# A change to a kernel

A Trainium2 kernel in raw Bass. Each change is traced through the code before it is run; then its result is given, and at the end why.

## The inputs

From the reference program:

~~~python
kernel_name = 'mk_gnn_resnorm_d4_gnn_r8_03eb74'
~~~

The reference program's inputs, by name, type and shape:

~~~text
x: float32 [1250, 1024]
src: int32 [21250]
dst: int32 [21250]
edge_type_8: int32 [21250]
L0_gnn_W: float32 [1024, 1024]
L0_gnn_b: float32 [1024]
L1_gnn_W_self0: float32 [1024, 1024]
L1_gnn_W_neigh0: float32 [1024, 1024]
L1_gnn_b0: float32 [1024]
L1_gnn_W_self1: float32 [1024, 1024]
L1_gnn_W_neigh1: float32 [1024, 1024]
L1_gnn_b1: float32 [1024]
L2_gnn_rms_w: float32 [1024]
L2_gnn_W_down: float32 [1024, 256]
L2_gnn_Wl: float32 [256, 256]
L2_gnn_Wr: float32 [256, 256]
L2_gnn_att: float32 [4, 64]
L2_gnn_W_up: float32 [256, 1024]
L3_gnn_weight: float32 [8, 1024, 1024]
L3_gnn_root: float32 [1024, 1024]
L3_gnn_bias: float32 [1024]
L3_gnn_w_gate: float32 [2048, 1024]
L3_gnn_b_gate: float32 [1024]
~~~

## The kernel

This version passes the check below. Parts that the changes do not touch are left out, as marked.

~~~python
from contextlib import ExitStack
import concourse.bass as bass
from concourse import mybir
F32 = mybir.dt.float32
F32R = mybir.dt.float32r
F16 = mybir.dt.float16
I32 = mybir.dt.int32
ALU = mybir.AluOpType
ACT = mybir.ActivationFunctionType
AX = mybir.AxisListType
N = 1250
D = 1024
NT = 10
EP = 125
# ... lines 15 to 20 stand in the diff
LN_EPS = 1e-5
RMS_EPS = 1e-6
NEG = -3.0e38
XS = 1024.0
KB = 1024
BASE = 16512
class Sem:
# ... lines 28 to 30 left out
class Queue:
    def __init__(self):
        self.items = []
        self.seen = {}
    def wait(self, tok):
        sem, v = tok
        if v > self.seen.get(sem, 0):
            self.seen[sem] = v
            self.items.append(lambda e: e.wait_ge(sem.h, v))
    def put(self, fn, deps, sem, k):
        last = {}
        for s, v in deps:
            last[s] = max(v, last.get(s, 0))
        for t in last.items():
            self.wait(t)
        if sem is None:
            self.items.append(fn)
            return None
        sem.n += k
        self.items.append(lambda e: fn(e).then_inc(sem.h, k))
        return (sem, sem.n)
    def run(self, e):
        for f in self.items:
            f(e)
def program(nc, x, src, dst, ety, w0, b0, ws0, wn0, bb0, ws1, wn1, bb1, rmsw, wdown, wl, wr, att, wup,
            wrel, root, bias, wgate, bgate, out):
    ctx = ExitStack()
    with ctx:
        def sem(name):
            return Sem(ctx.enter_context(nc.semaphore(name)))
        def at(name, shape, dt, kb):
            return nc.alloc_sbuf_tensor_at(name, shape, dt, offset=BASE + int(kb * KB))
        def dram(name, shape):
            return nc.dram_tensor(name, shape, F32, kind="Internal").ap()
        T0 = [dram(f"T0_{i}", (TPAD, N)) for i in range(3)]
        TR = dram("TR", (RPAD, N))
# ... lines 67 to 73 stand in the diff
        XR = dram("XR", (N, 256))
        PE, DV, AC, PL, SP = Queue(), Queue(), Queue(), Queue(), Queue()
        P, V, A, G = sem("P"), sem("V"), sem("A"), sem("G")
        dmas = []
        def dsem(name):
            s = sem(name)
            dmas.append(s)
            return s
        def pe(fn, *deps):
            return PE.put(fn, deps, P, 1)
        def dv(fn, *deps, chain=True):
            if chain:
                DV.wait((V, V.n))
            return DV.put(fn, deps, V, 1)
        def ac(fn, *deps):
            return AC.put(fn, deps, A, 1)
        def pl(fn, *deps):
            return PL.put(fn, deps, G, 1)
        def dma(q, s, o, i, *deps, scattered=False):
            return q.put(lambda e: e.dma_start(o, i, allow_slow_non_contiguous=scattered), deps, s, 16)
        def barrier(also=()):
            for q in (PE, DV, AC, SP):
                for s in (P, V, A, *bar_dmas, *also):
                    q.wait((s, s.n))
        banks = [ctx.enter_context(nc.psum_tensor(f"ps{i}", [128, 512], F32)) for i in range(8)]
        free = [[] for _ in range(8)]
        turn = [0]
        def bank(n=8):
            b = turn[0] % n
            turn[0] += 1
            return b, banks[b]
        def mm(b, ap, pairs, *deps):
            for t in (*free[b], *deps):
                PE.wait(t)
            n = len(pairs)
            for q, (l, r) in enumerate(pairs):
                f = (lambda e, l=l, r=r, q=q: e.matmul(ap, l, r, start=(q == 0), stop=(q == n - 1)))
                tok = PE.put(f, (), P if q == n - 1 else None, 1)
            return tok
        ident = at("ident", [128, 128], F32, 0)
# ... lines 114 to 116 left out
        bc = at("bc", [128, D], F32, 6)
# ... lines 118 to 126 left out
        onesr = at("onesr", [128, 2], F32R, 20.5625)
        deg = at("deg", [128, 10], F32, 20.625)
        dis = at("dis", [128, 10], F32, 20.6875)
        t10 = at("t10", [128, 2, 10], F32, 20.75)
        dinv = at("dinv", [128, 10], F32, 20.875)
        st = at("st", [128, 3, 2, 6], F32, 20.9375)
        mv = at("mv", [128, 3, 12], F32, 21.125)
# ... lines 134 to 142 stand in the diff
        g1 = pl(lambda e: e.memset(lmask[:, :], 1.0))
        pl(lambda e: e.affine_select(out=ident[:, :], in_=ident[:, :], compare_op=ALU.not_equal, fill=1.0, base=0,
                                     pattern=[[-1, 128]], channel_multiplier=1), g0)
        pl(lambda e: e.affine_select(out=lmask[:, :], in_=lmask[:, :], compare_op=ALU.is_gt, fill=0.0, base=0,
# ... lines 147 to 153 stand in the diff
            t_e = dma(SP, s_e, ei[:, n, :], a.rearrange("(p t) -> p t", t=ET))
        s_z0 = dsem("s_z0")
        for t in T0:
            t_z0 = dma(SP, s_z0, t.rearrange("(p a) (b f) -> p (a b) f", p=128, f=625),
                       zero[:, None, :].broadcast_to([128, 20, 625]), g_zero)
        s_w0 = dsem("s_w0")
        wnat = at("wnat", [128, 8, D], F32, O + 120)
        t_w0 = dma(SP, s_w0, wnat[:, :, :], w0.rearrange("(k p) n -> p k n", p=128))
        s_bc = dsem("s_bc")
# ... lines 163 to 168 stand in the diff
        dv(lambda e: e.scalar_tensor_tensor(out=key[:, 1, :], in0=ef[:, 2, :], scalar=float(N), in1=ef[:, 0, :],
                                            op0=ALU.mult, op1=ALU.add))
        t_key = dv(lambda e: e.scalar_tensor_tensor(out=key[:, 1, :], in0=key[:, 1, :], scalar=float(N),
                                                    in1=ef[:, 1, :], op0=ALU.mult, op1=ALU.add))
        t_adr = {}
        def dedupe(w, t0, n):
            for g in range(t0, t0 + n, 4):
                ts = list(range(g, min(g + 4, t0 + n)))
                b, ps = bank()
                for t in free[b]:
                    PE.wait(t)
                for m, t in enumerate(ts):
                    tok = mm(b, ps[0:EP, 125 * m:125 * m + 125],
                             [(key[:, w, t:t + 1].broadcast_to([EP, EP]), ident[0:EP, 0:EP])], t_key, g_const)
                for m, t in enumerate(ts):
                    pv = ps[0:EP, 125 * m:125 * m + 125]
                    dv(lambda e, pv=pv, t=t: e.tensor_scalar(
                        out=eqj[:, 0, :], in0=pv, scalar1=key[:, w, t:t + 1], scalar2=0.0, op0=ALU.is_equal,
                        op1=ALU.add, accum_out=cnt[:, w, t:t + 1]), tok)
                    last = dv(lambda e, pv=pv, t=t: e.scalar_tensor_tensor(
                        out=eqj[:, 1, :], in0=pv, scalar=key[:, w, t:t + 1], in1=lmask[0:EP, 0:125],
                        op0=ALU.is_equal, op1=ALU.mult, accum_out=dup[:, w, t:t + 1]))
# ... lines 191 to 207 left out
        s_t0 = [dsem(f"s_t0{i}") for i in range(3)]
# ... lines 209 to 216 left out
        s_xin = [dsem(f"s_xin{i}") for i in range(3)]
        s_xin_use = [[], [], []]
        bar_dmas = []
        def transpose_rows(i, tile, dst_t, deps, scale=None, use=None):
            r = ROWS[i]
            for h in range(2):
                b, ps = bank()
                for t in (*free[b], *deps):
                    PE.wait(t)
                for m in range(4):
                    k = 4 * h + m
                    f = (lambda e, k=k, m=m, ps=ps: e.transpose(
                        ps[:, 128 * m:128 * m + r], tile[0:r, 128 * k:128 * k + 128], ident[0:r, 0:r]))
                    tok = PE.put(f, (), P if m == 3 else None, 1)
                pv = ps[:, :].rearrange("p (m c) -> p m c", m=4)[:, :, 0:r]
                if scale is None:
                    free[b] = [ac(lambda e, pv=pv, h=h: e.activation(
                        dst_t[:, 4 * h:4 * h + 4, 128 * i:128 * i + r], pv, ACT.Copy), tok)]
                else:
                    for m in range(4):
                        k = 4 * h + m
                        free[b] = [ac(lambda e, pv=pv, k=k, m=m: e.mul(
                            dst_t[:, k, 128 * i:128 * i + r], pv[:, m, :], scale[:, k:k + 1]), tok)]
            return tok
        PE.wait(g_const)
# ... lines 242 to 245 left out
        for k in range(8):
            for h in range(2):
                b, ps = bank()
                for t in (*free[b], t_w0):
                    PE.wait(t)
# ... lines 251 to 258 left out
        for i in range(NT):
            r = ROWS[i]
            for j in range(2):
# ... lines 262 to 264 left out
                free[b] = [dv(lambda e, i=i, j=j, r=r, ps=ps: e.tensor_tensor(
                    yraw[0:r, i, 512 * j:512 * j + 512], ps[0:r, :], bc[0:r, 512 * j:512 * j + 512], ALU.add),
                    tok, t_b, chain=False)]
        for q in range(5):
            dedupe(1, 34 * q, 34)
        s_z1 = dsem("s_z1")
# ... lines 271 to 273 left out
        s_tr = dsem("s_tr")
        for t in range(ET):
            scatter(s_tr, TR, 1, t, RPAD * N - 1, t_z1, (s_tr, s_tr.n), t_adr[1, t])
        t_tr = (s_tr, s_tr.n)
        s_em = dsem("s_em")
# ... lines 279 to 281 left out
        bar_dmas = [s_w0, s_bc, *s_xin]
        barrier()
        bp = at("bp", [128, NT, N], F32R, O + 120)
        slab = [[at(f"slab{a}{i}", [128, N], F32, O + 5 * (3 * a + i)) for i in range(3)] for a in range(2)]
        s_sl = [[dsem(f"s_sl{a}{i}") for i in range(3)] for a in range(2)]
        used = [[], []]
        for i in range(NT):
            r, a = ROWS[i], i % 2
            toks = [dma(SP, s_sl[a][n], slab[a][n][0:r, :], T0[n][128 * i:128 * i + r, :], t_t0[n], *used[a])
                    for n in range(3)]
            dv(lambda e, a=a, r=r: e.tensor_tensor(slab[a][0][0:r, :], slab[a][0][0:r, :], slab[a][1][0:r, :], ALU.add),
               *toks)
            dv(lambda e, a=a, r=r: e.tensor_tensor(slab[a][0][0:r, :], slab[a][0][0:r, :], slab[a][2][0:r, :], ALU.add))
            dv(lambda e, a=a, r=r, i=i: e.tensor_tensor(
                slab[a][0][0:r, 128 * i:128 * i + r], slab[a][0][0:r, 128 * i:128 * i + r], ident[0:r, 0:r], ALU.add))
            used[a] = [dv(lambda e, a=a, r=r, i=i: e.tensor_copy(bp[0:r, i, :], slab[a][0][0:r, :]))]
        t_bp = used[1][0]
        def degrees(mat, dst, *deps):
            b, ps = bank()
            t0 = dv(lambda e: e.memset(dst[:, :], 1.0))
            for i in range(NT):
                tok = mm(b, ps[0:ROWS[i], 2 * i:2 * i + 2],
                         [(mat[0:ROWS[k], k, 128 * i:128 * i + ROWS[i]], onesr[0:ROWS[k], :]) for k in range(NT)], *deps)
            pv = ps[:, 0:20].rearrange("p (i c) -> p i c", c=2)
            dv(lambda e: e.tensor_copy(dst[:, 0:9], pv[:, 0:9, 0]), tok)
            free[b] = [dv(lambda e: e.tensor_copy(dst[0:98, 9:10], pv[0:98, 9:10, 0]), tok)]
        def rsqrt(y, v, t, deps=()):
            s = ac(lambda e: e.activation(y, v, ACT.Sqrt), (V, V.n), *deps)
            dv(lambda e: e.reciprocal(y, y), s)
            dv(lambda e: e.tensor_tensor(t, v, y, ALU.mult))
# ... lines 312 to 317 stand in the diff
        ylo = at("ylo", [128, NT, D], F32R, O + 80)
        yt = [at(f"yt{i}", [128, D], F32, O + 30 + 4 * i) for i in range(2)]
        for i in range(NT):
            r, a = ROWS[i], i % 2
            t0 = dv(lambda e, i=i, r=r, a=a: e.tensor_scalar(
                out=yt[a][0:r, :], in0=yraw[0:r, i, :], scalar1=dis[0:r, i:i + 1], scalar2=None, op0=ALU.mult))
            t1 = ac(lambda e, i=i, r=r, a=a: e.activation(yhi[0:r, i, :], yt[a][0:r, :], ACT.Copy), t0)
# ... lines 325 to 332 stand in the diff
            r = ROWS[i]
            for h in range(2):
                dv(lambda e, h=h: e.bn_stats(st[0:r, m, h, :], z[0:r, 512 * h:512 * h + 512]), *deps, chain=(h == 0))
            dv(lambda e: e.bn_aggr(mv[0:r, m, 0:2], st[0:r, m, :, :].rearrange("p a b -> p (a b)")))
            dv(lambda e: e.tensor_scalar(out=mv[0:r, m, 2:3], in0=mv[0:r, m, 1:2], scalar1=LN_EPS, scalar2=None,
                                         op0=ALU.add))
            rsqrt(mv[0:r, m, 3:4], mv[0:r, m, 2:3], mv[0:r, m, 4:5])
            return dv(lambda e: e.tensor_scalar(out=o[0:r, :], in0=z[0:r, :], scalar1=mv[0:r, m, 0:1],
                                                scalar2=mv[0:r, m, 3:4], op0=ALU.subtract, op1=ALU.mult))
        used = [[], []]
        for i in range(NT):
            r, a = ROWS[i], i % 2
            t_x = dma(SP, s_xr[a], xres[a][0:r, :], x[128 * i:128 * i + r, :], *used[a])
            for j in range(2):
                b, ps = bank()
                c = slice(512 * j, 512 * j + 512)
                tok = mm(b, ps[0:r, :], [(bp[0:ROWS[k], k, 128 * i:128 * i + r], y[0:ROWS[k], k, c])
                                         for k in range(NT) for y in (yhi, ylo)])
                free[b] = [dv(lambda e, i=i, r=r, a=a, c=c, ps=ps: e.scalar_tensor_tensor(
                    out=zt[a][0:r, c], in0=ps[0:r, :], scalar=dis[0:r, i:i + 1], in1=xres[a][0:r, c],
                    op0=ALU.mult, op1=ALU.add), tok, t_x, *used[a], chain=False)]
            t_n = layer_norm(i, zt[a], zt[a], a)
            t_o = dma(AC, s_xo[a], X1[128 * i:128 * i + r, :], zt[a][0:r, :], t_n)
            t_p = transpose_rows(i, zt[a], xT, [t_n])
            used[a] = [t_n, t_o, t_p]
        bar_dmas = [*s_xr, *s_xo]
        barrier()
        am = at("am", [128, NT, N], F32R, O + 40)
        for k in range(NT):
            rk = ROWS[k]
            for g in range(3):
                b, ps = bank()
                ds = list(range(4 * g, min(4 * g + 4, NT)))
                for t in free[b]:
                    PE.wait(t)
# ... lines 368 to 375 left out
        for k in range(NT):
            rk = ROWS[k]
# ... lines 378 to 383 left out
        barrier()
# ... lines 385 to 388 left out
        s_wb = [dsem(f"s_wb{i}") for i in range(3)]
        s_ho = [dsem(f"s_ho{i}") for i in range(4)]
# ... lines 391 to 398 left out
        def sage(ws, wn, bias_v, dest, relu):
            t_b = dma(SP, s_bc, bc[:, :], bias_v.rearrange("(a n) -> a n", a=1).broadcast_to([128, D]))
            for j in range(2):
                n1, t_n = load_w(wn, j)
                n2, t_s = load_w(ws, j)
                for i in range(NT):
# ... lines 405 to 408 left out
                    t1 = ac(lambda e, i=i, r=r, ps=ps: e.activation(hhi[0:r, i, :], ps[0:r, :], ACT.Copy), tok)
# ... lines 410 to 433 left out
        bar_dmas = [*s_wb, *s_ho, s_bc]
        sage(ws0, wn0, bb0, HD, True)
        barrier()
        lt = [at(f"lt{i}", [128, D], F32, O + 89 + 4 * i) for i in range(4)]
        s_lt = [dsem(f"s_lt{i}") for i in range(4)]
        used = [[], [], [], []]
        for i in range(NT):
            r, a = ROWS[i], i % 4
            t_l = dma(SP, s_lt[a], lt[a][0:r, :], HD[128 * i:128 * i + r, :], *used[a])
            used[a] = [transpose_rows(i, lt[a], xT, [t_l])]
        bar_dmas = [*s_lt]
        barrier()
        bar_dmas = [*s_wb, *s_ho, s_bc]
        sage(ws1, wn1, bb1, ZD, False)
        barrier()
# ... lines 449 to 452 left out
        s_zl = [dsem(f"s_zl{i}") for i in range(3)]
        s_x2 = [dsem(f"s_x2{i}") for i in range(3)]
        used = [[], [], []]
        for i in range(NT):
            r, a = ROWS[i], i % 3
            t0 = dma(SP, s_zl[a], zl[a][0:r, :], ZD[128 * i:128 * i + r, :], *used[a])
            t1 = dma(SP, s_zl[a], xl2[a][0:r, :], X1[128 * i:128 * i + r, :], *used[a])
            dv(lambda e, a=a, r=r: e.tensor_tensor(zl[a][0:r, :], zl[a][0:r, :], xl2[a][0:r, :], ALU.add), t0, t1)
            t_n = layer_norm(i, zl[a], zl[a], a)
            t_o = dma(AC, s_x2[a], X2[128 * i:128 * i + r, :], zl[a][0:r, :], t_n)
# ... lines 463 to 469 left out
            AC.wait(t_rw)
            t_p = transpose_rows(i, xn[a], xT, [t_s], scale=rw)
            used[a] = [t_n, t_s, t_o, t_p]
        bar_dmas = [*s_zl, *s_x2, s_bc]
        barrier()
# ... lines 475 to 483 left out
        s_wd = dsem("s_wd")
# ... lines 485 to 497 left out
        s_xl = dsem("s_xl")
        for i in range(NT):
# ... lines 500 to 506 left out
            t0 = dv(lambda e, i=i, r=r, ps=ps: e.tensor_copy(xrn[0:r, i, :], ps[0:r, 256:512]), chain=False)
# ... lines 508 to 519 left out
        for i0, i1, r in ((0, 9, 128), (9, 10, 98)):
            t_ed = diag_logits(dv, zg, zh, ed, atb, xlx, xrn, i0, i1, r, t_wd)
        s_ed = dsem("s_ed")
# ... lines 523 to 531 left out
        s_g = [dsem(f"s_g{i}") for i in range(2)]
        s_sc = dsem("s_sc")
        t_ee = {}
        used = [[], []]
# ... lines 536 to 541 left out
        for t in range(ET):
            a, m = (t // NB) % 2, t % NB
            for buf, tab, row in ((gl, XL, 0), (gr, XR, 1)):
                tok = PL.put(lambda e, buf=buf, tab=tab, row=row, a=a, m=m, t=t: e.indirect_dma_start(
                    out=buf[a][:, m, :], out_offset=None, in_=tab,
                    in_offset=bass.IndirectOffsetOnAxis(ap=ei[:, row, t:t + 1], axis=0)),
                    (t_xl, *used[a]), s_g[a], 16)
            if m == NB - 1:
# ... lines 550 to 552 left out
                used[a] = [last]
# ... lines 554 to 559 left out
        t_sc = (s_sc, s_sc.n)
        for k in range(NT):
            rk = ROWS[k]
            blk = (lambda k=k, rk=rk: am[0:rk, k, 128 * k:128 * k + rk])
            t_am = dv(lambda e, blk=blk, rk=rk: e.tensor_tensor(blk(), blk().bitcast(F32), ident[0:rk, 0:rk],
                                                                ALU.add), chain=False)
        bar_dmas = [s_wd, s_xl, s_ed, *s_g]
# ... lines 567 to 573 stand in the diff
        gT = at("gT", [128, 2, N], F32, O + 10)
        wu = at("wu", [128, 2, D], F32, O + 20)
        mx = at("mx", [128, 2, 4], F32, O + 28)
        rd = at("rd", [128, 2, 4], F32, O + 28.0625)
        s_eb = [dsem(f"s_eb{i}") for i in range(2)]
        t_wu = dma(SP, s_wd, wu[:, :, :], wup.rearrange("(k p) n -> p k n", p=128))
        t_exp, t_eb, eb_used, t_max = {}, {}, [[], []], {}
        pt_used = [[] for _ in range(NPT)]
        pb_used = [[] for _ in range(6)]
        pturn = [0]
        parts_of, t_sum, t_gn = {}, {}, {}
        def load_logits(i):
            r, a = ROWS[i], i % 2
            t_eb[i] = dma(SP, s_eb[a], eb[a][0:r, :, :], EM[128 * i:128 * i + r, :].rearrange("p (s h) -> p s h", h=4),
                          t_sc, *eb_used[a])
        def maxima(i):
            r, a = ROWS[i], i % 2
            t_max[i] = dv(lambda e: e.tensor_reduce(
                out=mx[0:r, a, :], in_=eb[a][0:r, :, :].rearrange("p s h -> p h s"), axis=AX.X, op=ALU.max, negate=True),
                t_eb[i], *eb_used[a], chain=False)
        def exponentials(i, h):
            r, a, n = ROWS[i], i % 2, (4 * i + h) % 6
# ... lines 596 to 599 left out
        def turn_over(i, h):
            r, s = ROWS[i], (4 * i + h) % 6
            parts_of[i, h] = []
            for g in range(3):
                ks = list(range(4 * g, min(4 * g + 4, NT)))
                b, ps = bank(6)
                for t in (*free[b], t_exp[i, h]):
                    PE.wait(t)
# ... lines 608 to 641 left out
        def turn_back(i):
            r = ROWS[i]
            b, ps = bank(6)
            for t in (*free[b], t_gn[i]):
                PE.wait(t)
# ... lines 647 to 658 left out
        for g, (i, h) in enumerate(heads):
# ... lines 660 to 667 left out
            if g > 0:
                weighted_sum(*heads[g - 1])
            if h == 1 and i > 0:
                normalise(i - 1)
            if h == 3 and i > 0:
                turn_back(i - 1)
        weighted_sum(NT - 1, 3)
# ... lines 675 to 834 stand in the diff
        @block.sync
        def _(e):
            SP.run(e)
        @block.tensor
        def _(e):
            PE.run(e)
        @block.vector
        def _(e):
            DV.run(e)
        @block.scalar
        def _(e):
            AC.run(e)
        @block.gpsimd
        def _(e):
            PL.run(e)
def diag_logits(dv, zg, zh, ed, atb, xlx, xrn, i0, i1, r, dep):
    for i in range(i0, i1):
        dv(lambda e, i=i: e.tensor_tensor(zg[0:r, i, :].rearrange("p (h d) -> p h d", h=4), xlx[0:r, i, :, 0:64],
                                          xrn[0:r, i, :].rearrange("p (h d) -> p h d", h=4), ALU.add), dep)
        dv(lambda e, i=i: e.scalar_tensor_tensor(out=zh[0:r, i, :], in0=zg[0:r, i, :], scalar=0.2, in1=zg[0:r, i, :],
                                                 op0=ALU.mult, op1=ALU.max))
        dv(lambda e, i=i: e.tensor_tensor(zg[0:r, i, :], zh[0:r, i, :], atb[0:r, :], ALU.mult))
        t = dv(lambda e, i=i: e.tensor_reduce(out=ed[0:r, i, :], in_=zg[0:r, i, :].rearrange("p (h d) -> p h d", h=4),
                                              axis=AX.X, op=ALU.add))
    return t
# ... lines 860 to 865 stand in the diff
    from concourse.bass_utils import run_bass_kernel_spmd
# ... lines 867 to 873 stand in the diff
    program(nc, *args)
    r = run_bass_kernel_spmd(nc, [arrays], core_ids=[0])
    return r.results[0]["out_0"]
~~~

## The check

Each version is built for the chip and then run in the instruction-level simulator with its race detector on. The run must end, and the outputs must be finite and agree with the reference within bounds. A version can fail by a data race, a semaphore race, a deadlock, NaN or inf, wrong values, a read of memory that it has not written, or a refusal by the build. The simulator fills memory that was never written with NaN and refuses most reads of bytes that still belong to an earlier tile.

## Change 1, to the kernel above

~~~diff
--- before.py
+++ after.py
@@ -15,6 +15,8 @@
 ET = 170
 NREL = 8
 ROWS = [128] * 9 + [98]
+HW = [640, 610]
+HC = [[(0, 384), (384, 256)], [(0, 384), (384, 226)]]
 CH = [(0, 418), (418, 416), (834, 416)]
 TPAD = 1280
 RPAD = 10240
@@ -67,7 +69,6 @@
         EM = dram("EM", (TPAD, N * 4))
         X1 = dram("X1", (N, D))
         X2 = dram("X2", (N, D))
-        X3 = dram("X3", (N, D))
         HD = dram("HD", (N, D))
         ZD = dram("ZD", (N, D))
         XL = dram("XL", (N, 256))
@@ -134,9 +135,14 @@
         rw = at("rw", [128, 8], F32, 21.3125)
         brel = at("brel", [128, 8], F32, 21.34375)
         bg = at("bg", [128, 8], F32, 21.375)
-        ones16 = at("ones16", [128, 128], F16, 21.4375)
-        O = 21.75
+        ident16 = at("ident16", [128, 128], F16, 21.4375)
         onesf = at("onesf", [128, 2], F32, 21.6875)
+        stb = at("stb", [128, NT, 2, 6], F32, 21.75)
+        mvb = at("mvb", [128, NT, 2], F32, 22.25)
+        rsd = at("rsd", [128, NT], F32, 22.34375)
+        vpe = at("vpe", [128, NT], F32, 22.40625)
+        nmr = at("nmr", [128, NT], F32, 22.46875)
+        O = 22.53125
         g_zero = pl(lambda e: e.memset(zero[:, :], 0.0))
         g_neg = pl(lambda e: e.memset(neg[:, :], NEG))
         g0 = pl(lambda e: e.memset(ident[:, :], 0.0))
@@ -147,7 +153,6 @@
                                      pattern=[[-1, 128]], channel_multiplier=1), g1)
         pl(lambda e: e.iota(trash_i[:, 0:1], pattern=[[0, 1]], base=N * N, channel_multiplier=1))
         pl(lambda e: e.iota(trash_i[:, 1:2], pattern=[[0, 1]], base=NREL * N * N, channel_multiplier=1))
-        pl(lambda e: e.memset(ones16[:, :], 1.0))
         g_const = pl(lambda e: e.memset(onesf[:, :], 1.0))
         s_e = dsem("s_e")
         for n, a in enumerate((src, dst, ety)):
@@ -163,6 +168,7 @@
         t_b = dma(SP, s_bc, bc[:, :], b0.rearrange("(a n) -> a n", a=1).broadcast_to([128, D]))
         t_ef = dv(lambda e: e.tensor_copy(ef[:, :, :], ei[:, :, :]), t_e)
         dv(lambda e: e.tensor_copy(trash[:, :], trash_i[:, :]), g_const, chain=False)
+        dv(lambda e: e.tensor_copy(ident16[:, :], ident[:, :]), chain=False)
         dv(lambda e: e.tensor_copy(onesr[:, :], onesf[:, :]), chain=False)
         dv(lambda e: e.scalar_tensor_tensor(out=key[:, 0, :], in0=ef[:, 1, :], scalar=float(N), in1=ef[:, 0, :],
                                             op0=ALU.mult, op1=ALU.add))
@@ -312,6 +318,16 @@
             dv(lambda e: e.tensor_tensor(t, t, y, ALU.mult))
             dv(lambda e: e.tensor_scalar(out=t, in0=t, scalar1=-0.5, scalar2=1.5, op0=ALU.mult, op1=ALU.add))
             return dv(lambda e: e.tensor_tensor(y, y, t, ALU.mult))
+        def stats(i, j, v, deps):
+            return dv(lambda e: e.bn_stats(stb[0:ROWS[i], i, j, :], v), *deps, chain=False)
+        def aggregate(i):
+            r = ROWS[i]
+            return dv(lambda e: e.bn_aggr(mvb[0:r, i, :], stb[0:r, i, :, :].rearrange("p a b -> p (a b)")))
+        def rstd(i0, i1):
+            dv(lambda e: e.tensor_scalar(out=vpe[:, i0:i1], in0=mvb[:, i0:i1, 1], scalar1=LN_EPS, scalar2=None, op0=ALU.add))
+            rsqrt(rsd[:, i0:i1], vpe[:, i0:i1], nmr[:, i0:i1])
+            return dv(lambda e: e.scalar_tensor_tensor(out=nmr[:, i0:i1], in0=mvb[:, i0:i1, 0], scalar=-1.0,
+                                                       in1=rsd[:, i0:i1], op0=ALU.mult, op1=ALU.mult))
         degrees(bp, deg, t_bp)
         rsqrt(dis[:, :], deg[:, :], t10[:, 0, :])
         yhi = at("yhi", [128, NT, D], F32R, O + 40)
@@ -325,8 +341,8 @@
             t_y = dv(lambda e, i=i, r=r, a=a: e.tensor_tensor(
                 ylo[0:r, i, :], yt[a][0:r, :], yhi[0:r, i, :].bitcast(F32), ALU.subtract), t1)
         barrier()
-        zt = [at(f"zt{i}", [128, D], F32, O + 170 + 4 * i) for i in range(2)]
-        xres = [at(f"xres{i}", [128, D], F32, O + 178 + 4 * i) for i in range(2)]
+        zt = [at(f"zt{i}", [128, D], F32, O + 169 + 4 * i) for i in range(2)]
+        xres = [at(f"xres{i}", [128, D], F32, O + 177 + 4 * i) for i in range(2)]
         s_xr = [dsem(f"s_xr{i}") for i in range(2)]
         s_xo = [dsem(f"s_xo{i}") for i in range(2)]
         def layer_norm(i, z, o, m, deps=()):
@@ -567,7 +583,7 @@
         barrier()
         eb = [at(f"eb{i}", [128, N, 4], F32, O + 123 + 19.75 * i) for i in range(2)]
         pb = [at(f"pb{i}", [128, N], F32, O + 30 + 4.90625 * i) for i in range(2)]
-        pb += [at(f"pb{i + 2}", [128, N], F32, O + 162.5 + 4.90625 * i) for i in range(4)]
+        pb += [at(f"pb{i + 2}", [128, N], F32, O + 163 + 4.90625 * i) for i in range(4)]
         NPT = 11
         pt = [at(f"pt{i}", [128, 4, 128], F32, O + 89 + 2 * i) for i in range(NPT)]
         gn = at("gn", [128, NT, 256], F32, O)
@@ -675,160 +691,239 @@
         normalise(NT - 1)
         turn_back(NT - 1)
         t_gT = (A, A.n)
+        z3 = [at(f"z3{i}", [128, D], F32, O + 123 + 4 * i) for i in range(NT)]
+        s_2l = dsem("s_2l")
+        t_2l = [dma(SP, s_2l, z3[i][0:ROWS[i], :], X2[128 * i:128 * i + ROWS[i], :], *eb_used[0],
+                    *(eb_used[1] if i > 3 else ())) for i in range(NT)][-1]
         bar_dmas = [*s_eb, s_wd]
         barrier()
+        mh = at("mh", [128, 8, 640], F32R, O)
+        ml = at("ml", [128, 8, 640], F32R, O + 20)
         xh = at("xh", [128, NT, D], F16, O + 40)
         xo = at("xo", [128, NT, D], F16, O + 60)
-        z3 = [at(f"z3{i}", [128, D], F32, O + 80 + 4 * i) for i in range(3)]
-        x2l = [at(f"x2l{i}", [128, D], F32, O + 92 + 4 * i) for i in range(3)]
-        xsc = [at(f"xsc{i}", [128, D], F32, O + 104 + 4 * i) for i in range(3)]
-        s_2l = [dsem(f"s_2l{i}") for i in range(3)]
-        s_3o = [dsem(f"s_3o{i}") for i in range(3)]
-        used = [[], [], []]
-        for i in range(NT):
-            r, a = ROWS[i], i % 3
-            t0 = dma(SP, s_2l[a], x2l[a][0:r, :], X2[128 * i:128 * i + r, :], *used[a])
-            for j in range(2):
-                b, ps = bank()
-                c = slice(512 * j, 512 * j + 512)
-                tok = mm(b, ps[0:r, :], [(gT[:, k, 128 * i:128 * i + r], wu[:, k, c]) for k in range(2)])
-                free[b] = [dv(lambda e, r=r, a=a, c=c, ps=ps: e.tensor_tensor(z3[a][0:r, c], ps[0:r, :], x2l[a][0:r, c], ALU.add),
-                              tok, t0, *used[a], chain=False)]
-            t_n = layer_norm(i, z3[a], z3[a], a)
-            t_o = dma(AC, s_3o[a], X3[128 * i:128 * i + r, :], z3[a][0:r, :], t_n)
-            t1 = ac(lambda e, r=r, a=a, i=i: e.mul(xsc[a][0:r, :], z3[a][0:r, :], XS), t_n, *used[a])
-            t1 = ac(lambda e, r=r, a=a, i=i: e.activation(xh[0:r, i, :], xsc[a][0:r, :], ACT.Copy), t1)
-            t2 = dv(lambda e, r=r, a=a, i=i: e.tensor_tensor(xo[0:r, i, :], xsc[a][0:r, :], xh[0:r, i, :], ALU.subtract), t1)
-            used[a] = [t_n, t_o, t2]
-        bar_dmas = [*s_2l, *s_3o]
-        barrier()
-        mt = at("mt", [128, 8, N], F32, O)
-        a16 = at("a16", [128, NT, N], F16, O + 80)
-        ar = [at(f"ar{i}", [128, N], F32, O + 104.5 + 5 * i) for i in range(2)]
-        acc = at("acc", [128, 8, N], F32, O + 114.5)
-        wq = [at(f"wq{i}", [128, 8, 256], F32, O + 154 + 8 * i) for i in range(3)]
-        ib = at("ib", [128, N], F32, O + 178)
-        s_ar = [dsem(f"s_ar{i}") for i in range(2)]
+        a16 = [at(f"a16{i}", [128, NT, 640], F16, O + 80 + 12.5 * i) for i in range(2)]
+        acc = at("acc", [128, 8, N], F32, O + 123)
+        wraw = [at(f"wraw{i}", [128, 8, 128], F32, O + 163 + 4 * i) for i in range(3)]
+        whl = [at(f"whl{i}", [128, 2, 8, 128], F32R, O + (105, 113, 175)[i]) for i in range(3)]
+        ar = [at(f"ar{i}", [128, 640], F32, 1 + 2.5 * i) for i in range(4)]
+        asum = at("asum", [128, 640], F32, 11)
+        ib = at("ib", [128, 640], F32, 13.5)
+        tmp = [at(f"tmp{i}", [128, 384], F32, 16 + 1.5 * i) for i in range(3)]
+        s_ar = [dsem(f"s_ar{i}") for i in range(4)]
         s_wq = [dsem(f"s_wq{i}") for i in range(3)]
         s_br = dsem("s_br")
         dma(SP, s_br, brel[:, :], bias.rearrange("(k p) -> p k", p=128), scattered=True)
         t_br = dma(SP, s_br, bg[:, :], bgate.rearrange("(k p) -> p k", p=128), scattered=True)
-        wq_used = [[], [], []]
-        ar_used = [[], []]
-        qturn = [0]
-        def load_q(w, c):
-            n = qturn[0] % 3
-            qturn[0] += 1
-            return n, dma(SP, s_wq[n], wq[n][:, :, :],
-                          w.rearrange("(k p) n -> p k n", p=128)[:, :, 256 * c:256 * c + 256], *wq_used[n])
-        a_free = []
-        def load_counts(rel):
-            for k in range(NT):
-                a, rk = k % 2, ROWS[k]
-                t0 = dma(SP, s_ar[a], ar[a][0:rk, :], TR[rel * N + 128 * k:rel * N + 128 * k + rk, :], t_tr, *ar_used[a])
-                tok = ac(lambda e, k=k, rk=rk, a=a: e.activation(a16[0:rk, k, :], ar[a][0:rk, :], ACT.Copy), t0, *a_free)
-                ar_used[a] = [tok]
-            return tok
-        def apply(w, first):
-            for q in range(4):
-                n, t_w = load_q(w, q)
-                for o in (2 * q, 2 * q + 1):
-                    for c0, cn in CH:
+        ar_used = [[] for _ in range(4)]
+        a_free = [[], []]
+        t_pad = [dv(lambda e, a=a: e.memset(a16[a][:, 9, :], 0.0), chain=False) for a in range(2)][-1]
+        halves = [(h, rel) for rel in range(NREL) for h in range(2)]
+        def load_counts(n, k):
+            (h, rel), q, rk = halves[n], (NT * n + k) % 4, ROWS[k]
+            w = HW[h]
+            t0 = dma(SP, s_ar[q], ar[q][0:rk, 0:w], TR[rel * N + 128 * k:rel * N + 128 * k + rk, 640 * h:640 * h + w],
+                     t_tr, *ar_used[q])
+            t = ac(lambda e: e.activation(a16[n % 2][0:rk, k, 0:w], ar[q][0:rk, 0:w], ACT.Copy), t0, t_pad, *a_free[n % 2])
+            ar_used[q] = [t]
+            return t
+        wlist = [wrel[rel, o] for h, rel in halves for o in range(8)]
+        wlist += [w[o] for _ in range(2) for w in (root, wgate[1], wgate[0]) for o in range(8)]
+        t_raw, t_hi, t_w = {}, {}, {}
+        raw_used = [[], [], []]
+        whl_used = [[], [], []]
+        def w_load(n):
+            if n < len(wlist):
+                t_raw[n] = dma(SP, s_wq[n % 3], wraw[n % 3][:, :, :], wlist[n], *raw_used[n % 3])
+        def w_hi(n):
+            if n < len(wlist):
+                t_hi[n] = ac(lambda e: e.activation(whl[n % 3][:, 0, :, :], wraw[n % 3][:, :, :], ACT.Copy),
+                             t_raw[n], *whl_used[n % 3])
+        def w_lo(n):
+            if n < len(wlist):
+                t_w[n] = dv(lambda e: e.tensor_tensor(whl[n % 3][:, 1, :, :], wraw[n % 3][:, :, :],
+                                                      whl[n % 3][:, 0, :, :].bitcast(F32), ALU.subtract),
+                            t_hi[n], chain=False)
+                raw_used[n % 3] = [t_w[n]]
+        for n in range(3):
+            w_load(n)
+        ones = at("ones", [128, 128], F32, 0.5)
+        dv(lambda e: e.memset(ones[:, :], 1.0))
+        dv(lambda e: e.memset(mvb[:, :, :], 1.0))
+        for i in range(NT):
+            r = ROWS[i]
+            for j in range(2):
+                b, ps = bank()
+                c = slice(512 * j, 512 * j + 512)
+                tok = mm(b, ps[0:r, :], [(gT[:, k, 128 * i:128 * i + r], wu[:, k, c]) for k in range(2)], t_gT, t_wu)
+                free[b] = [dv(lambda e, r=r, i=i, c=c, ps=ps: e.tensor_tensor(z3[i][0:r, c], ps[0:r, :], z3[i][0:r, c], ALU.add),
+                              tok, t_2l, chain=False)]
+                stats(i, j, z3[i][0:r, c], free[b])
+            aggregate(i)
+            t_cnt = load_counts(0, i)
+            if i in (4, 9):
+                t_rs = rstd(i - 4, i + 1)
+                for q in range(i - 4, i + 1):
+                    r = ROWS[q]
+                    t1 = ac(lambda e, r=r, q=q: e.activation(z3[q][0:r, :], z3[q][0:r, :], ACT.Identity,
+                                                             scale=rsd[0:r, q:q + 1], bias=nmr[0:r, q:q + 1]), t_rs)
+                    t1 = ac(lambda e, r=r, q=q: e.mul(xh[0:r, q, :], z3[q][0:r, :], XS), t1)
+                    t_x3 = dv(lambda e, r=r, q=q: e.scalar_tensor_tensor(
+                        out=xo[0:r, q, :], in0=z3[q][0:r, :], scalar=XS, in1=xh[0:r, q, :], op0=ALU.mult,
+                        op1=ALU.subtract), t1, chain=False)
+        t_m = [[], []]
+        def split_m(f, c, o0, cn, src_ap, *deps):
+            t = ac(lambda e: e.activation(mh[:, f, o0:o0 + cn], src_ap, ACT.Copy), *deps)
+            t = dv(lambda e: e.tensor_tensor(ml[:, f, o0:o0 + cn], src_ap, mh[:, f, o0:o0 + cn].bitcast(F32),
+                                             ALU.subtract), t, chain=False)
+            t_m[c] = [t]
+            return t
+        step = [0]
+        def weigh(h, evac, *deps):
+            for o in range(8):
+                n = step[0]
+                step[0] += 1
+                w_hi(n + 2)
+                w_load(n + 3) if n + 3 not in t_raw else None
+                hi, lo = whl[n % 3][:, 0], whl[n % 3][:, 1]
+                for c, (o0, cn) in enumerate(HC[h]):
+                    b, ps = bank()
+                    tok = mm(b, ps[:, 0:cn], [p for k in range(8) for p in (
+                        (hi[:, k, :], mh[:, k, o0:o0 + cn]), (hi[:, k, :], ml[:, k, o0:o0 + cn]),
+                        (lo[:, k, :], mh[:, k, o0:o0 + cn]))], t_w[n], *t_m[c])
+                    evac(o, c, 640 * h + o0, o0, cn, b, ps, tok)
+                whl_used[n % 3] = [tok]
+                w_lo(n + 2)
+                yield o
+        tmp_n = [0]
+        t_acc = {}
+        for n in range(2):
+            w_hi(n)
+            w_lo(n)
+        def add_scaled(rel):
+            def evac(o, c, c0, o0, cn, b, ps, tok):
+                q = tmp_n[0] % 3
+                tmp_n[0] += 1
+                t = dv(lambda e: e.tensor_tensor(tmp[q][:, 0:cn], ps[:, 0:cn], ib[:, o0:o0 + cn], ALU.mult), tok, chain=False)
+                free[b] = [t]
+                if rel == 0:
+                    dv(lambda e: e.tensor_scalar(out=acc[:, o, c0:c0 + cn], in0=tmp[q][:, 0:cn], scalar1=brel[:, o:o + 1],
+                                                 scalar2=None, op0=ALU.add), t, t_br, t_x3)
+                else:
+                    dv(lambda e: e.tensor_tensor(acc[:, o, c0:c0 + cn], tmp[q][:, 0:cn], acc[:, o, c0:c0 + cn], ALU.add), t)
+            return evac
+        def total_counts(n, t):
+            return dv(lambda e: e.tensor_reduce(out=asum[:, 0:HW[halves[n][0]]],
+                                                in_=a16[n % 2][:, :, 0:HW[halves[n][0]]].rearrange("p k d -> p d k"),
+                                                axis=AX.X, op=ALU.add), t)
+        t_as = total_counts(0, t_cnt)
+        for n, (h, rel) in enumerate(halves):
+            av = a16[n % 2]
+            for f in range(8):
+                for c, (o0, cn) in enumerate(HC[h]):
+                    b, ps = bank()
+                    tok = mm(b, ps[:, 0:cn], [(x[0:ROWS[k], k, 128 * f:128 * f + 128], av[0:ROWS[k], k, o0:o0 + cn])
+                                              for k in range(NT) for x in (xh, xo)], t_cnt, t_x3)
+                    free[b] = [split_m(f, c, o0, cn, ps[:, 0:cn], tok)]
+                if f == 0:
+                    for o0, cn in HC[h]:
                         b, ps = bank()
-                        oo = 128 * (o % 2)
-                        tok = mm(b, ps[:, 0:cn], [(wq[n][:, k, oo:oo + 128], mt[:, k, c0:c0 + cn]) for k in range(8)],
-                                 t_w, t_mt)
-                        if first:
-                            free[b] = [dv(lambda e, o=o, c0=c0, cn=cn, ps=ps: e.tensor_scalar(
-                                out=acc[:, o, c0:c0 + cn], in0=ps[:, 0:cn], scalar1=brel[:, o:o + 1], scalar2=None,
-                                op0=ALU.add), tok, t_br, chain=False)]
-                        else:
-                            free[b] = [dv(lambda e, o=o, c0=c0, cn=cn, ps=ps: e.tensor_tensor(
-                                acc[:, o, c0:c0 + cn], ps[:, 0:cn], acc[:, o, c0:c0 + cn], ALU.add),
-                                tok, t_acc, chain=False)]
-                wq_used[n] = [tok]
-        t_acc = (V, 0)
-        for rel in range(NREL):
-            t_a = load_counts(rel)
-            for c0, cn in CH:
-                b, ps = bank()
-                tok = mm(b, ps[:, 0:cn], [(ones16[0:ROWS[k], :], a16[0:ROWS[k], k, c0:c0 + cn]) for k in range(NT)], t_a)
-                dv(lambda e, c0=c0, cn=cn, ps=ps: e.tensor_scalar(
-                    out=ib[:, c0:c0 + cn], in0=ps[:, 0:cn], scalar1=1.0, scalar2=XS, op0=ALU.max, op1=ALU.mult), tok)
-                free[b] = [dv(lambda e, c0=c0, cn=cn: e.reciprocal(ib[:, c0:c0 + cn], ib[:, c0:c0 + cn]))]
-            t_ib = free[b][0]
-            for c0, cn in CH:
-                for f in range(8):
+                        tok = mm(b, ps[:, 0:cn], [(ones[:, :], asum[:, o0:o0 + cn])], t_as)
+                        dv(lambda e, o0=o0, cn=cn, ps=ps: e.tensor_scalar(
+                            out=ib[:, o0:o0 + cn], in0=ps[:, 0:cn], scalar1=1.0, scalar2=XS, op0=ALU.max, op1=ALU.mult), tok)
+                        free[b] = [dv(lambda e, o0=o0, cn=cn: e.reciprocal(ib[:, o0:o0 + cn], ib[:, o0:o0 + cn]))]
+            a_free[n % 2] = [(P, P.n)]
+            for o in weigh(h, add_scaled(rel)):
+                if n + 1 < len(halves):
+                    if o < 5:
+                        load_counts(n + 1, 2 * o)
+                        t_cnt = load_counts(n + 1, 2 * o + 1)
+                    if o == 6:
+                        t_as = total_counts(n + 1, t_cnt)
+        zx = at("zx", [128, 8, 640], F32, O + 80)
+        zz = [at(f"zz{i}", [128, 384], F32, 1 + 1.5 * i) for i in range(3)]
+        on = [at(f"on{i}", [128, D], F32, O + 80 + 4 * i) for i in range(5)]
+        s_out = dsem("s_out")
+        t_out = ()
+        def x_turned(o, tiles, ps):
+            for m, i in enumerate(tiles):
+                r = ROWS[i]
+                for q, x in enumerate((xh, xo)):
+                    PE.items.append(lambda e, m=m, i=i, r=r, q=q, x=x: e.matmul(
+                        ps[:, 128 * m:128 * m + r], x[0:r, i, 128 * o:128 * o + 128], ident16[0:r, 0:r],
+                        start=(q == 0), stop=(q == 1))) if (m, q) != (len(tiles) - 1, 1) else None
+            return PE.put(lambda e: e.matmul(ps[:, 128 * m:128 * m + r], x[0:r, i, 128 * o:128 * o + 128],
+                                             ident16[0:r, 0:r], start=False, stop=True), (), P, 1)
+        for h in range(2):
+            tiles = [[5 * h, 5 * h + 1, 5 * h + 2], [5 * h + 3, 5 * h + 4]]
+            for f in range(8):
+                for c, (o0, cn) in enumerate(HC[h]):
                     b, ps = bank()
-                    tok = mm(b, ps[:, 0:cn], [(h[0:ROWS[k], k, 128 * f:128 * f + 128], a16[0:ROWS[k], k, c0:c0 + cn])
-                                              for k in range(NT) for h in (xh, xo)], t_a)
-                    t_mt = dv(lambda e, f=f, c0=c0, cn=cn, ps=ps: e.tensor_tensor(
-                        mt[:, f, c0:c0 + cn], ps[:, 0:cn], ib[:, c0:c0 + cn], ALU.mult), tok, t_ib, chain=False)
-                    free[b] = [t_mt]
-            a_free = [tok]
-            apply(wrel[rel], rel == 0)
-            t_acc = (V, V.n)
-        bar_dmas = [*s_ar, *s_wq, s_br]
-        barrier()
-        x3l = [at(f"x3l{i}", [128, D], F32, O + 40 + 4 * i) for i in range(4)]
-        s_3l = [dsem(f"s_3l{i}") for i in range(4)]
-        used = [[], [], [], []]
-        for i in range(NT):
-            r, a = ROWS[i], i % 4
-            t_l = dma(SP, s_3l[a], x3l[a][0:r, :], X3[128 * i:128 * i + r, :], *used[a])
-            used[a] = [transpose_rows(i, x3l[a], mt, [t_l])]
-        t_mt = (A, A.n)
-        apply(root, False)
-        t_u = (V, V.n)
-        bar_dmas = [*s_3l, *s_wq]
-        barrier()
-        rT = at("rT", [128, 8, N], F32, O + 40)
-        th = [at(f"th{i}", [128, 418], F32, O + 80 + 2 * i) for i in range(3)]
-        zz = [at(f"zz{i}", [128, 418], F32, O + 86 + 2 * i) for i in range(3)]
-        used = [[], [], []]
-        nq = 0
-        for q in range(4):
-            n1, t1 = load_q(wgate[0:D, :], q)
-            n2, t2 = load_q(wgate[D:2 * D, :], q)
-            for o in (2 * q, 2 * q + 1):
-                oo = 128 * (o % 2)
-                for c0, cn in CH:
+                    for t in free[b]:
+                        PE.wait(t)
+                    tok = x_turned(f, tiles[c], ps)
+                    free[b] = [split_m(f, c, o0, cn, ps[:, 0:cn], tok)]
+            def add_root(o, c, c0, o0, cn, b, ps, tok):
+                free[b] = [dv(lambda e: e.scalar_tensor_tensor(
+                    out=acc[:, o, c0:c0 + cn], in0=ps[:, 0:cn], scalar=1.0 / XS, in1=acc[:, o, c0:c0 + cn],
+                    op0=ALU.mult, op1=ALU.add), tok)]
+                t_acc[o, c] = free[b][0]
+            def keep_zx(o, c, c0, o0, cn, b, ps, tok):
+                free[b] = [dv(lambda e: e.tensor_scalar(
+                    out=zx[:, o, o0:o0 + cn], in0=ps[:, 0:cn], scalar1=1.0 / XS, scalar2=bg[:, o:o + 1],
+                    op0=ALU.mult, op1=ALU.add), tok, *t_out, t_br, chain=False)]
+            def gate(o, c, c0, o0, cn, b, ps, tok):
+                q = tmp_n[0] % 3
+                tmp_n[0] += 1
+                bx, px = bank()
+                for t in free[bx]:
+                    PE.wait(t)
+                tx = x_turned(o, tiles[c], px)
+                t = ac(lambda e: e.activation(tmp[q][:, 0:cn], acc[:, o, c0:c0 + cn], ACT.Tanh), (V, V.n))
+                t1 = dv(lambda e: e.tensor_tensor(zz[q][:, 0:cn], ps[:, 0:cn], zx[:, o, o0:o0 + cn], ALU.add), tok, chain=False)
+                free[b] = [t1]
+                t2 = dv(lambda e: e.scalar_tensor_tensor(
+                    out=tmp[q][:, 0:cn], in0=px[:, 0:cn], scalar=-1.0 / XS, in1=tmp[q][:, 0:cn], op0=ALU.mult,
+                    op1=ALU.add), t, tx, chain=False)
+                t3 = dv(lambda e: e.tensor_tensor(zz[q][:, 0:cn], zz[q][:, 0:cn], tmp[q][:, 0:cn], ALU.mult), t1, t2)
+                free[bx] = [dv(lambda e: e.scalar_tensor_tensor(
+                    out=acc[:, o, c0:c0 + cn], in0=px[:, 0:cn], scalar=2.0 / XS, in1=zz[q][:, 0:cn], op0=ALU.mult,
+                    op1=ALU.add), t3)]
+            for o in weigh(h, add_root):
+                pass
+            for o in weigh(h, keep_zx):
+                pass
+            for f in range(8):
+                for c, (o0, cn) in enumerate(HC[h]):
+                    split_m(f, c, o0, cn, acc[:, f, 640 * h + o0:640 * h + o0 + cn], t_acc[f, c], (P, P.n))
+            for o in weigh(h, gate):
+                pass
+            t_r = (V, V.n)
+            for m, i in enumerate(range(5 * h, 5 * h + 5)):
+                r = ROWS[i]
+                for j in range(2):
                     b, ps = bank()
-                    a = nq % 3
-                    nq += 1
-                    tok = mm(b, ps[:, 0:cn], [(wq[n1][:, k, oo:oo + 128], acc[:, k, c0:c0 + cn]) for k in range(8)] +
-                             [(wq[n2][:, k, oo:oo + 128], mt[:, k, c0:c0 + cn]) for k in range(8)], t1, t2)
-                    t3 = ac(lambda e, a=a, o=o, c0=c0, cn=cn: e.activation(th[a][:, 0:cn], acc[:, o, c0:c0 + cn], ACT.Tanh),
-                            *used[a])
-                    dv(lambda e, a=a, o=o, cn=cn, c0=c0: e.tensor_tensor(
-                        th[a][:, 0:cn], th[a][:, 0:cn], mt[:, o, c0:c0 + cn], ALU.subtract), t3, chain=False)
-                    free[b] = [dv(lambda e, a=a, o=o, cn=cn, ps=ps: e.scalar_tensor_tensor(
-                        out=zz[a][:, 0:cn], in0=ps[:, 0:cn], scalar=bg[:, o:o + 1], in1=th[a][:, 0:cn],
-                        op0=ALU.add, op1=ALU.mult), tok)]
-                    t4 = dv(lambda e, a=a, o=o, c0=c0, cn=cn: e.scalar_tensor_tensor(
-                        out=rT[:, o, c0:c0 + cn], in0=mt[:, o, c0:c0 + cn], scalar=2.0, in1=zz[a][:, 0:cn],
-                        op0=ALU.mult, op1=ALU.add))
-                    used[a] = [t4]
-            wq_used[n1] = [tok]
-            wq_used[n2] = [tok]
-        t_r = (V, V.n)
-        on = [at(f"on{i}", [128, D], F32, O + 92 + 4 * i) for i in range(3)]
-        s_out = [dsem(f"s_out{i}") for i in range(3)]
-        used = [[], [], []]
-        for i in range(NT):
-            r, a = ROWS[i], i % 3
-            for h in range(2):
-                b, ps = bank()
-                for t in (*free[b], t_r):
-                    PE.wait(t)
-                for m in range(4):
-                    f = (lambda e, m=m, h=h, ps=ps, i=i, r=r: e.transpose(
-                        ps[0:r, 128 * m:128 * m + 128], rT[:, 4 * h + m, 128 * i:128 * i + r], ident[:, :]))
-                    tok = PE.put(f, (), P if m == 3 else None, 1)
-                free[b] = [ac(lambda e, h=h, ps=ps, r=r, a=a: e.activation(
-                    on[a][0:r, 512 * h:512 * h + 512], ps[0:r, :], ACT.Copy), tok, *used[a])]
-            t_n = layer_norm(i, on[a], on[a], a, deps=[(A, A.n)])
-            used[a] = [dma(SP, s_out[a], out[128 * i:128 * i + r, :], on[a][0:r, :], t_n)]
+                    for t in (*free[b], t_r):
+                        PE.wait(t)
+                    for q in range(4):
+                        f = (lambda e, q=q, j=j, ps=ps, i=i, r=r: e.transpose(
+                            ps[0:r, 128 * q:128 * q + 128], acc[:, 4 * j + q, 128 * i:128 * i + r], ident[:, :]))
+                        tok = PE.put(f, (), P if q == 3 else None, 1)
+                    t = ac(lambda e, j=j, ps=ps, r=r, m=m: e.activation(
+                        on[m][0:r, 512 * j:512 * j + 512], ps[0:r, :], ACT.Copy), tok, t_r)
+                    free[b] = [t, stats(i, j, ps[0:r, :], (tok,))]
+                aggregate(i)
+            t_rs = rstd(5 * h, 5 * h + 5)
+            for m, i in enumerate(range(5 * h, 5 * h + 5)):
+                r = ROWS[i]
+                if m % 2:
+                    t = ac(lambda e, r=r, i=i, m=m: e.activation(
+                        on[m][0:r, :], on[m][0:r, :], ACT.Identity, scale=rsd[0:r, i:i + 1], bias=nmr[0:r, i:i + 1]),
+                        t_rs, (A, A.n))
+                else:
+                    t = dv(lambda e, r=r, i=i, m=m: e.tensor_scalar(
+                        out=on[m][0:r, :], in0=on[m][0:r, :], scalar1=mvb[0:r, i, 0:1], scalar2=rsd[0:r, i:i + 1],
+                        op0=ALU.subtract, op1=ALU.mult), (A, A.n), chain=False)
+                t_out = (dma(SP, s_out, out[128 * i:128 * i + r, :], on[m][0:r, :], t),)
         for s in dmas:
             SP.wait((s, s.n))
         block = ctx.enter_context(nc.Block())
@@ -860,6 +955,7 @@
 _INS = ["x", "src", "dst", "edge_type_8", "L0_gnn_W", "L0_gnn_b", "L1_gnn_W_self0", "L1_gnn_W_neigh0", "L1_gnn_b0",
         "L1_gnn_W_self1", "L1_gnn_W_neigh1", "L1_gnn_b1", "L2_gnn_rms_w", "L2_gnn_W_down", "L2_gnn_Wl", "L2_gnn_Wr",
         "L2_gnn_att", "L2_gnn_W_up", "L3_gnn_weight", "L3_gnn_root", "L3_gnn_bias", "L3_gnn_w_gate", "L3_gnn_b_gate"]
+_TILED = ("L3_gnn_weight", "L3_gnn_root", "L3_gnn_w_gate")
 def kernel(**inputs):
     import numpy as np
     import concourse.bacc as bacc
@@ -867,7 +963,11 @@
     nc = bacc.Bacc("TRN2", target_bir_lowering=False, num_devices=1)
     arrays, args = {}, []
     for name in _INS:
-        a = np.ascontiguousarray(inputs[name])
+        a = np.asarray(inputs[name])
+        if name in _TILED:
+            a = a.reshape(-1, 8, 128, 8, 128).transpose(0, 3, 2, 1, 4)
+            a = a[0] if len(a) == 1 else a
+        a = np.ascontiguousarray(a)
         arrays[f"in_{name}"] = a
         args.append(nc.dram_tensor(f"in_{name}", a.shape, mybir.dt.from_np(a.dtype), kind="ExternalInput").ap())
     args.append(nc.dram_tensor("out_0", (N, D), F32, kind="ExternalOutput").ap())
~~~

### Trace

1. Hunks in order.
- Constants `HW`, `HC` are added and DRAM `X3` is dropped.
- `ident16` replaces `ones16`. `stb`, `mvb`, `rsd`, `vpe`, `nmr` are new, and `O` moves from 21.75 to 22.53125.
- The Pool memset of `ones16` goes, and a DVE copy fills `ident16`.
- `stats`, `aggregate`, `rstd` are new helpers.
- Relative to `O`, `zt`/`xres` move down 1 KB, and `pb[2..5]` move up 0.5 KB.
- The last phase is rewritten: `z3` prefetch, halves of 640/610 columns, F32R hi/lo weights, counts in `a16`, `acc` updated in place, outputs through `on`.
- The host tiles three weights.

2. Do the small tiles fit? `stb` takes 480 B: 21.75 to 22.219, below 22.25. `mvb` takes 80 B to 22.328, below 22.34375. `rsd`, `vpe`, `nmr` take 40 B each in 64 B slots, and the last ends at 22.508. `ident16` takes 256 B to 21.6875, where `onesf` starts.

3. Top of space, in bytes. `xres[1]` ends at 16512 + (22.53125+185)*1024 = 229024, below 229376. `bp` is 50000 B, so it ends at O+168.83, under `zt` at O+169. `eb[1]` ends at O+162.29, under `pb` at O+163. Tiles declared in left-out lines cannot be summed.

4. Last phase layout.
- `mh` O..20, `ml` 20..40, `xh` 40..60, `xo` 60..80, `a16` 80..105, `whl` 105..121.
- `acc` 123..162.07, `wraw` 163..175, `whl[2]` 175..183.
- Low area: `ones` 0.5..1, `ar` 1..11, `asum` 11..13.5, `ib` 13.5..16, `tmp` 16..20.5, then `onesr` at 20.5625.

Nothing live collides except by intent: `gT`/`wu` under `mh`/`ml`, and `z3` under `acc`.

5. Is the `z3` prefetch before the barrier safe? z3[0..3] cover O+123..139, inside `eb[0]`, and wait for `eb_used[0]`. z3[4] reaches O+143, into `eb[1]` at 142.75, and `*(eb_used[1] if i > 3 else ())` covers it. z3[9] ends at O+163, exactly where `pb[2]` starts. The assignment to `eb_used` is in left-out lines. `t_2l` is (s_2l, 160), the whole total, so no partial count is trusted.

6. Does `barrier()` miss Pool's scatters before the low area is reused? `load_logits` waits `t_sc`, and every `ar` load waits `t_tr`. `asum`, `ib`, `tmp` are written after `t_cnt`, which follows those loads. `ones` at 0.5 is written without `t_tr`; its former owner stands in left-out lines.

7. Is `ident16` copied before `ident` is ready? The preceding DVE copy waits `g_const`, Pool's last increment of G, so the same queue has waited.

8. First LN. `mvb` is set to 1.0 everywhere, so `rstd` over 128 rows reads defined data at i=9 (98 rows). `stats` waits `free[b]`, and `aggregate` chains on V. At i=4 and i=9 ACT scales `z3` after `t_rs`, `mul` waits that token, and `xo` waits `mul`. `acc` overlays `z3`; its first write waits `t_x3`, whose producer waited the last ACT read.

9. Counts. For n=0, k=0..9 use ar slots 0,1,2,3,0,1,2,3,0,1; n=1 starts at 10%4=2. Each reuse waits `ar_used`. Is the tail of chunk 9 unwritten for `total_counts`? `t_pad` zeroes a16[:,9,:] first, and rows 98 up stay zero. Buffer 1 always has width 610 and is read to 610. Overwriting a16 for n+1 waits `a_free` from n-1. The DVE reduction of n-1 was earlier consumed by the `ones` matmul through `t_as`, before that P value.

10. `asum` is rewritten at o==6. Its PE reader completed before the DVE op on `ib` that waited `tok`. The `ib` rewrite is chained behind all its readers.

11. Weights. Steps number 16*8 + 2*3*8 = 176, the length of `wlist`. Step 0: w_hi(2), w_load(3) waiting t_w[0], w_lo(2). Middle step 50: w_hi(52) uses slot 1, last read at step 49, whose `tok` is in `whl_used[1]`; w_load(53) waits t_w[50]. Step 175: the guards skip all three. No wait points forward, so no cycle appears. Each `s_wq` has only one load in flight.

12. `mh` reuse: ACT writes after a PE token later than the earlier weigh matmuls. The Trainium skill's TensorE page has matmuls complete in program order, so those reads are over. The acc split waits `(P, P.n)`. `ml` follows the ACT token, and `t_m[c]` holds the last V value per chunk.

13. Host tiling: reshape axes (r,k,p,o,n) become (r,o,p,k,n), so `wrel[rel, o]` is [128,8,128] with row 128k+p. `a[0]` applies to root alone. wgate[1] multiplies x and wgate[0] multiplies the update, as in the old code.

14. `x_turned`: do the late-bound names go wrong? The inner lambdas bind by default arguments. The final one sees the last m, i, r and x=xo, with start False. Each column group closes before the next start, so clearing the bank's bits does no harm. `evac` variables belong to each call.

15. Gate algebra: zz=(ps+zx)(tanh−x), then 2x+zz, with 1/XS in each place, equals the old form. Tanh waits `(V, V.n)`, so tmp[q] is free. `zz` lies over `ar`, whose ACT reads are long past.

16. Outputs. `on` overlays `zx`; ACT waits `t_r`. In h=1 `keep_zx` waits s_out=80, all five loads issued so far, and the next five depend on later work. PSUM operands are one per DVE instruction, 4-byte, at most 512 columns.

17. Suspicion: in the last stage ACT copies `ps[0:r, :]` after `tok, t_r` while `stats(i, j, ps[0:r, :], (tok,))` reads the same bank on DVE. Nothing orders the two. The Trainium skill's PSUM page counts ACT-read against DVE-read on one bank and quadrant as a collision on silicon. Both are reads, so neither order changes data; `free[b]` holds both tokens, so the next PE write waits for both. Whether the race detector flags two reads is not shown, so this stays open.

18. Weighing: no unordered write, short wait, cycle or unwritten read was found. The riskiest new access is the paired bank read of step 17. A conflict check that includes read pairs would report it; a detector that needs a write would not. The write side is closed by `free[b] = [t, stats(...)]`. The forecast is a pass, with B as the main alternative.

Verdict before the run: it passes the check (chance of passing: 70 in 100).

### Result

The version failed with a data race.

~~~text
PsumBankConflict: PSUM bank conflict (core 0): Activation READ(ps0) and the earlier DVE READ(ps0) both use PSUM bank 0, partitions 0-31, and nothing orders them: the earlier instruction is DVE instruction #2886 and engine Activation is only synchronized with DVE instructions through #2885.
Prior Instruction I-26216 : DVE BNStats wait:S[P]>=1487 out=[dt.float32@stb_75_set:[[120, 128], [1, 6]]] in=[dt.float32@ps0_set:[[512, 128], [1, 512]]]  update:S[V]++1
Current Instruction I-28859 : ACT Activation wait:S[V]>=2885 out=[dt.float32@on0_200_set:[[1024, 128], [1, 512]]] in=[dt.float32@ps0_set:[[512, 128], [1, 512]], 0, 1, 0] func=ActivationFunctionType.Copy  update:S[A]++1
~~~

## Trying a fix

Step 17 named this pair. DVE #2886 is `stats` (BNStats on ps0, waiting P>=1487); the Activation copy into `on0` waits V>=2885, which is `t_r`, one short. A repair that keeps both PSUM reads must order them; `stats` waiting on the copy's token does so.

~~~diff
--- before.py
+++ after.py
@@ -911,5 +911,5 @@
                     t = ac(lambda e, j=j, ps=ps, r=r, m=m: e.activation(
                         on[m][0:r, 512 * j:512 * j + 512], ps[0:r, :], ACT.Copy), tok, t_r)
-                    free[b] = [t, stats(i, j, ps[0:r, :], (tok,))]
+                    free[b] = [t, stats(i, j, ps[0:r, :], (t,))]
                 aggregate(i)
             t_rs = rstd(5 * h, 5 * h + 5)
~~~

The copy already waits for `tok`, so a `stats` that waits for `t` follows both the transposes and the ACT read. `t` needs only `tok` and the earlier `t_r`, so no cycle forms, and no space changes. The other printed ACT and DVE pair, in `split_m`, is already ordered. What remains is the second half and the final numbers, which this failure kept from being checked. Chance of passing: 88 in 100.

The patched version passed the check.

The pass confirms that ordering `stats` after the ACT copy closes the conflict, and that the later work it hid holds up in the check; the patched version was not run on a chip. The patch cures the fault and gives up only the permission for the two reads to overlap. Making the copy wait for the `stats` token instead would also have ordered them. A repair need not keep two PSUM reads at all: `stats` could read `on[m]` in SBUF behind the copy, as `layer_norm` read `on[a]` before the change.

## Why change 1 failed

The deciding rule is bank × quadrant exclusion between engines, reads against reads included; the Trainium skill's PSUM page states it. Before the change ACT alone read the output transposes in PSUM, and `layer_norm` took its statistics from `on[a]` in SBUF behind `(A, A.n)`. The change has `stats` read them in PSUM too, and neither reader waits for the other. On a chip, reads that overlap in time raise `PSUM_COLLISION` and mostly return wrong data. This kernel on silicon: not run.

The trace in hindsight. The forecast was wrong. Step 17 found the exact pair and cited the right page, then noted that neither order changes data, and left the pair open because the detector's treatment of two reads was not shown. That neither order changes data answers an ordinary race, not a bank conflict. The two dependency lists alone showed that no order existed.

Step 18 rightly called the paired read the riskiest access and rightly said that `free[b] = [t, stats(...)]` closes the write side. That line orders only a later PE write, not the two readers, so it gave no ground for forecasting a pass. The unordered pair stood on every pass through the output loop, so a data race belonged first. The patched version keeps that line's two tokens and changes only what `stats` waits for.

Steps 3 and 4 give two ends slightly high: `eb[1]` ends at O+162.28125, not O+162.29, and `acc` at O+162.0625, not O+162.07; the fits still hold. Step 16 calls the five transfers counted by s_out=80 loads, but they are stores to `out`.

To carry over. When a change adds a PSUM access by another engine, check that it is ordered with every access of a different engine to the same bank × quadrant, disjoint columns included. A shared wait on the producing matmul or transpose does not order two readers, and two unordered reads already conflict.
